# A change to a kernel

A Trainium2 kernel in raw Bass. Each change is traced through the code before it is run; then its result is given, and at the end why.

## The inputs

From the reference program:

~~~python
kernel_name = 'mk_flamingo_gated_d1_seqx_r4_84b567'
~~~

The reference program's inputs, by name, type and shape:

~~~text
x: float32 [32, 256, 256]
ctx_1024: float32 [32, 77, 256]
mask_BxS2_ik0: int32 [32, 77]
g_xattn: float32 [1]
g_ffn: float32 [1]
L0_xattn_Wq: float32 [256, 256]
L0_xattn_bq: float32 [256]
L0_xattn_Wk: float32 [256, 256]
L0_xattn_bk: float32 [256]
L0_xattn_Wv: float32 [256, 256]
L0_xattn_bv: float32 [256]
L0_xattn_Wfc: float32 [256, 256]
L0_xattn_bfc: float32 [256]
L0_ffn_gate_kernel: float32 [256, 8]
L0_ffn_w0_kernel: float32 [8, 256, 512]
L0_ffn_w1_kernel: float32 [8, 256, 512]
L0_ffn_wo_kernel: float32 [8, 512, 256]
~~~

## The kernel

This version passes the check below. Parts that the changes do not touch are left out, as marked.

~~~python
from contextlib import ExitStack
import concourse.bass as bass
from concourse import mybir
F32 = mybir.dt.float32
BF16 = mybir.dt.bfloat16
F32R = mybir.dt.float32r
I32 = mybir.dt.int32
U32 = mybir.dt.uint32
ALU = mybir.AluOpType
ACT = mybir.ActivationFunctionType
AX_X = mybir.AxisListType.X
P = 128
EPS = 1e-5
MASKED = -1e10
TOP_K = 2
ROW = 2
def flamingo_gated_layer(nc, x, ctx_in, mask, g_xattn, g_ffn, Wq, bq, Wk, bk, Wv, bv, Wfc, bfc,
                         gate_kernel, w0, w1, wo, out):
    B, S, D = x.shape
    K2 = ctx_in.shape[1]
    HD = 16
    H = D // HD
    QT = S // P
    NT = B * QT
    DC = D // P
    E, _, F = w0.shape
    FC = F // P
    scale = float(HD) ** -0.5
# ... lines 29 to 36 left out
    HK = H * K2
    CH = -(-HK // P)
# ... lines 39 to 41 left out
    REGION = NT + 1
    MOE_T = NT * TOP_K + E
    SPARE = MOE_T - NT * TOP_K + 1
    RW = D + ROW
    routed = nc.dram_tensor("routed_rows", [(E * REGION + SPARE) * P, RW], F32, kind="Internal").ap()
# ... lines 47 to 54 left out
    split_w = nc.dram_tensor("split_weights", [NQ, P, 2 * QW], F32, kind="Internal").ap()
    with ExitStack() as ctx, ExitStack() as attention:
        memory = ctx
        def sb(name, shape, dt=F32):
            return memory.enter_context(nc.sbuf_tensor(name, shape, dt))
        def ps(name, shape, dt=F32):
            return ctx.enter_context(nc.psum_tensor(name, shape, dt))
        def sem(name):
            return ctx.enter_context(nc.semaphore(name))
# ... lines 64 to 71 left out
        etT = sb("etT", [P, 2, 2, DC, P], F32R)
        hgT = sb("hgT", [P, 2, FC, P], F32R)
        memory = attention
# ... lines 75 to 82 stand in the diff
        gates = sb("gates", [P, 2])
        tanhg = sb("tanhg", [P, 2])
        upper = sb("upper", [P, P], BF16)
# ... lines 86 to 93 left out
        head_i = sb("head_i", [P, CH, H], I32)
        head_f = sb("head_f", [P, CH, H])
        head_lt = sb("head_lt", [P, CH, H])
        head_of = sb("head_of", [P, CH, 3])
        token_id = sb("token_id", [P, NT])
        token_i = sb("token_i", [P, NT], I32)
# ... lines 100 to 105 stand in the diff
        xb = sb("xb", [P, 2, QT, D])
# ... lines 107 to 113 stand in the diff
        qT = sb("qT", [P, 2, 2, DC, S], F32R)
        kT = sb("kT", [P, DC, K2])
# ... lines 116 to 119 left out
        vbd = sb("vbd", [P, 2, CH, 3, VW])
        prob = sb("prob", [P, 2, CH * P])
        probT = sb("probT", [P, CH, P])
# ... lines 123 to 129 stand in the diff
        ve1 = sb("ve1", [P, QT])
        rs1 = sb("rs1", [P, QT])
        neg1 = sb("neg1", [P, QT])
        shift1 = sb("shift1", [P, QT])
        st2 = sb("st2", [P, 6])
# ... lines 135 to 140 stand in the diff
        top = sb("top", [P, 8])
        topi = sb("topi", [P, 8], U32)
# ... lines 143 to 146 left out
        egap = sb("egap", [P, 1])
        wsum = sb("wsum", [P, 1])
        wrec = sb("wrec", [P, 1])
# ... lines 150 to 154 left out
        base_i = sb("base_i", [P, E], I32)
# ... lines 156 to 173 left out
        banks4 = ps("banks4", [P, 4, 512])
        psS, psK, psY = banks4[:, 0:3], banks4[:, 3], banks4[:, 3, D:2 * D]
        psT = ps("psT", [P, 512])
        psG = ps("psG", [P, 512])
        psA = ps("psA", [P, 512])
        psB = ps("psB", [P, 512])
        raw_in, const_in, mask_in, gates_in = sem("raw_in"), sem("const_in"), sem("mask_in"), sem("gates_in")
        raw_w, w_lo, w_hi, split_out, w_in = sem("raw_w"), sem("w_lo"), sem("w_hi"), sem("split_out"), sem("w_in")
        gate_in, moe_in, x_in, ctx_in_s = sem("gate_in"), sem("moe_in"), [sem("x_in0"), sem("x_in1")], [sem("ctx_in0"), sem("ctx_in1")]
        x1_out, pad_out, scattered = [sem("x1_out0"), sem("x1_out1")], sem("pad_out"), [sem(f"scattered{j}") for j in range(4)]
        iota_done, ident_done, dv_const, sel_done = sem("iota_done"), sem("ident_done"), sem("dv_const"), sem("sel_done")
        wT_ps, wT_sb, tanh_done, valid_done = sem("wT_ps"), sem("wT_sb"), sem("tanh_done"), sem("valid_done")
        stat1, mvar1, eps1, rstd1, xn_done = sem("stat1"), sem("mvar1"), sem("eps1"), sem("rstd1"), sem("xn_done")
# ... lines 187 to 194 stand in the diff
        oT_ps, oT_sb, y_ps, x1_done = sem("oT_ps"), sem("oT_sb"), sem("y_ps"), sem("x1_done")
        stat2, mvar2, eps2, rstd2, xn2_done = sem("stat2"), sem("mvar2"), sem("eps2"), sem("rstd2"), sem("xn2_done")
        n2T_ps, n2T_sb, g_ps, r_ps = sem("n2T_ps"), sem("n2T_sb"), sem("g_ps"), sem("r_ps")
        l_cp, l_max, l_idx, l_idf, l_oh, l_any, gap_done = (
            sem(n) for n in ("l_cp", "l_max", "l_idx", "l_idf", "l_oh", "l_any", "gap_done"))
        egap_done, w_sum, w_rec, w_one, w_done = (sem(n) for n in ("egap_done", "w_sum", "w_rec", "w_one", "w_done"))
        pos_done, base_done, pick_done, slotf_done, slot_done = (
            sem(n) for n in ("pos_done", "base_done", "pick_done", "slotf_done", "slot_done"))
        row_copy, row_id = sem("row_copy"), sem("row_id")
        passed = {e.engine: sem(f"passed{n}") for n, e in enumerate((nc.sync, nc.gpsimd, nc.vector))}
        tab, tab_done = sem("tab"), sem("tab_done")
        et_in, etT_ps, etT_hi, etT_lo, h0_ps, h1_ps = [sem("et_in0"), sem("et_in1")], sem("etT_ps"), sem("etT_hi"), sem("etT_lo"), sem("h0_ps"), sem("h1_ps")
        hs_done, hg_done, hgT_ps, hgT_hi, hgT_lo, ey_ps, ey_done, eid_done, added = (
            sem(n) for n in ("hs_done", "hg_done", "hgT_ps", "hgT_hi", "hgT_lo", "ey_ps", "ey_done", "eid_done", "added"))
        CONST_LOADS = 1 + 3 * 2
        N_IOTA, N_SEL = 8, 3
        UNR = 2
        LOOPS = B // UNR
        PEELED = 2
        def batches(eng, body):
# ... lines 215 to 219 left out
            for u in range(UNR):
                body(B - UNR + u, u, LOOPS - 1)
        def tiles(eng, body, n=MOE_T, unroll=4):
            for u in range(unroll):
                body(u, u, 0)
            with eng.Fori(1, n // unroll - 1) as it:
# ... lines 226 to 229 left out
        def known(v, least):
            return not isinstance(v, int) or v >= least
        def below(v, end):
            return not isinstance(v, int) or v < end
        def after(eng, *waits):
            for done, v in waits:
# ... lines 236 to 241 stand in the diff
            def load_batch(b, u):
                sp.dma_start(xb[:, u], x_t[b] if isinstance(b, int) else x_t[bass.ds(b, 1)].rearrange("o p t d -> p (o t) d")).then_inc(x_in[u], 16)
                sp.dma_start(cb[:, u], ctx_in[b] if isinstance(b, int) else ctx_in[bass.ds(b, 1)].rearrange("o k d -> k (o d)")).then_inc(ctx_in_s[u], 16)
            sp.dma_start(xb[:, 0], x_t[0]).then_inc(x_in[0], 16)
            sp.dma_start(cb[:, 0], ctx_in[0]).then_inc(ctx_in_s[0], 16)
            for n, w in enumerate((Wk, Wq, Wv, Wfc)):
                sp.dma_start(raw[:, n], w.rearrange("(c p) d -> p c d", p=P)).then_inc(raw_in, 16)
            load_batch(1, 1)
            sp.dma_start(mask_sb, mask.rearrange("b k -> (b k)").rearrange("(o n) -> o n", o=1).to_broadcast([P, B * K2])).then_inc(mask_in, 16)
# ... lines 251 to 256 stand in the diff
                    sp.dma_start(w_raw[:, n], rows_[bass.ds(q * P, P), :]).then_inc(raw_w, 16)
                rows_ = wo.rearrange("e k d -> (e k) d")
                src = rows_[bass.ds(q * 2 * P, 2 * P), :].rearrange("(o p) d -> p o d", o=2)
                sp.dma_start(w_raw[:, 2].rearrange("p (o d) -> p o d", o=2), src).then_inc(raw_w, 16)
            def store_piece(q):
                sp.wait_ge(w_lo, FR * (q + 1))
                dst = split_w[q] if isinstance(q, int) else split_w[bass.ds(q, 1)].rearrange("o p n -> p (o n)")
                sp.dma_start(dst, w_part[:].rearrange("p s r f -> p (s r f)").bitcast(F32)).then_inc(split_out, 16)
            def fetch_piece(q):
                if q:
                    sp.wait_ge(w_in, 16 * q)
                sp.dma_start(w_all[:, q].rearrange("p s r f -> p (s r f)").bitcast(F32), split_w[q]).then_inc(w_in, 16)
            load_piece(0)
            def store_x1(i, slot_):
                sp.wait_ge(x1_done, i + 1)
                dst = out[i * P:(i + 1) * P, :] if isinstance(i, int) else out[bass.ds(i * P, P), :]
                sp.dma_start(dst, x1[:, slot_]).then_inc(x1_out[slot_], 16)
            def batch(b, u, n):
                if below(b, B - 2):
                    after(sp, (xn_done, QT * (b + 1)))
                    after(sp, (xg_done, QT * (b + 1)))
                    after(sp, (ctxT_ps, b + 1))
# ... lines 279 to 282 left out
                if not below(b, B - UNR):
                    sp.wait_ge(split_out, 16 * (LOOPS - 1))
                    for q in range(u * DC, (u + 1) * DC):
                        fetch_piece(q)
                if u == 1:
                    store_piece(n)
                    if below(b, B - 1):
# ... lines 290 to 307 stand in the diff
        @block.gpsimd
        def _(gp):
# ... lines 310 to 312 left out
            with nc.allow_non_contiguous_dma(reason="biases, one word a partition"):
                for n, v in enumerate((bq, bk, bv)):
                    for a in range(DC):
                        gp.dma_start(bias[:, n, a:a + 1], v[a * P:(a + 1) * P].rearrange("(q o) -> q o", o=1)).then_inc(const_in, 16)
            gp.iota(head_i[:], [[P, CH], [-K2, H]], base=0, channel_multiplier=1).then_inc(iota_done, 1)
# ... lines 318 to 329 left out
            def rstd_1(b):
                after(gp, (mvar1, QT * (b + 1)))
                gp.tensor_scalar(ve1[:], mv1[:, :, 1], EPS, 1.0, ALU.add, ALU.mult).then_inc(eps1, 1)
                gp.tensor_scalar(neg1[:], mv1[:, :, 0], 0.0, -1.0, ALU.add, ALU.mult).then_inc(eps1, 1)
# ... lines 334 to 336 left out
                gp.tensor_tensor(rs1[:], ve1[:], half_neg[:], ALU.pow).then_inc(neg1_done, 1)
                gp.wait_ge(neg1_done, b + 1)
                gp.tensor_tensor(shift1[:], neg1[:], rs1[:], ALU.mult).then_inc(rstd1, 1)
            def spread_keys(b, u):
                after(gp, *([(s_ps, QT * (b - 1))] if known(b, 2) else []))
                gp.tensor_copy(mrow[:, u], masked[:, bass.ds(b * K2, K2)]).then_inc(mrow_done, 1)
                gp.wait_ge(k_sb, b + 1)
                for a, c in ((a, c) for a in range(2) for c in range(DC)):
                    gp.tensor_tensor(kbd[:, u, a, c], kT2[:, a, c].bitcast(F32).rearrange("p (o k) -> p o k", o=1).to_broadcast([P, HC, K2]),
                                     own[:].rearrange("p (h o) -> p h o", o=1).to_broadcast([P, HC, K2]), ALU.mult).then_inc(kbd_done, 1)
            def residual(b, u, n):
# ... lines 348 to 350 left out
                for t in range(QT):
                    gp.tensor_tensor(xg[:, u, t], xb[:, u, t], bfc_rows[:], ALU.add).then_inc(xg_done, 1)
            gp.wait_ge(dv_const, 2)
            rstd_1(0)
            rstd_1(1)
            spread_keys(0, 0)
            residual(0, 0, 0)
# ... lines 358 to 368 stand in the diff
                    gp.indirect_dma_start(out=routed, out_offset=bass.IndirectOffsetOnAxis(ap=slot[:, u4, k:k + 1], axis=0),
                                          in_=rows[:, u4, k, :], in_offset=None).then_inc(scattered[u4], 16)
            def split_low(q, r):
                after(gp, (w_hi, FR * q + r + 1))
                gp.tensor_tensor(w_part[:, 1, r], w_raw[:, r], w_part[:, 0, r].bitcast(F32), ALU.subtract).then_inc(w_lo, 1)
            def batch(b, u, n):
                more, more2 = below(b, B - 1), below(b, B - 2)
                for t in range(QT):
                    i = b * QT + t
                    u4 = u * QT + t
                    if t == 0 and more:
                        spread_keys(b + 1, 1 - u)
                    if known(i, 4):
                        scatter(i - 4, u4)
                    if t == 1 and more:
                        residual(b + 1, 1 - u, n + u)
                    if t == 0 and more2:
# ... lines 386 to 401 stand in the diff
                r = gp.value_load(tblk_i[0:1, bass.ds(t, 1)], min_val=0, max_val=E * REGION + SPARE - 1)
                gp.dma_start(et[:, u % 2], routed[bass.ds(r * P, P), :]).then_inc(et_in[u % 2], 16)
            def add_rows(t, u):
                after(gp, (ey_done, t + 1), (eid_done, 2 * (t + 1)), *([(added, 16 * t)] if known(t, 1) else []))
                gp.indirect_dma_start(out=out, out_offset=bass.IndirectOffsetOnAxis(ap=eid[:, u:u + 1], axis=0),
                                      in_=ey[:, u % 2, :], in_offset=None, compute_op=ALU.add).then_inc(added, 16)
            gp.wait_ge(tab_done, 1)
# ... lines 409 to 414 stand in the diff
                if known(t, 2):
                    add_rows(t - 2, (u - 2) % 4)
# ... lines 417 to 421 left out
            gp.wait_ge(added, 16 * MOE_T)
        @block.scalar
# ... lines 424 to 432 stand in the diff
                if known(b, 1):
                    act.wait_ge(v_nat, b)
                act.copy(ctxT[:].rearrange("p c k -> p (c k)"), psK[:, 0:DC * K2]).then_inc(ctxT_sb, 1)
            def norm_1(b, u):
                act.wait_ge(rstd1, b + 1)
                if known(b, 1):
                    act.wait_ge(xT_ps, b)
                for t in range(QT):
# ... lines 441 to 447 stand in the diff
                    act.activation(qT[:, u, 0, a], psA[:, a * S:(a + 1) * S], ACT.Identity, bias=bias[:, 0, a:a + 1]).then_inc(q_sb, 1)
            def t_evac(i, g):
# ... lines 450 to 452 left out
                    act.wait_ge(o_ps, i)
                act.copy(probT[:, c0:c1].rearrange("p c q -> p (c q)"), psT[:, 0:(c1 - c0) * P]).then_inc(t_sb, 1)
# ... lines 455 to 470 stand in the diff
                    act.wait_ge(split_out, 16 * q)
                act.copy(w_part[:, 0, r], w_raw[:, r]).then_inc(w_hi, 1)
            def copy_row(i, u4):
                act.wait_ge(xn2_done, i + 1)
                act.copy(rows[:, u4, 1, 0:D], rows[:, u4, 0, 0:D]).then_inc(row_copy, 1)
            def v_first(b):
                act.wait_ge(v_nat, b + 1)
                act.copy(vparts[:, 0], psA[0:K2, 0:D]).then_inc(v_part, 1)
# ... lines 479 to 487 left out
            def batch(b, u, n):
                more, more2 = below(b, B - 1), below(b, B - 2)
                for t in range(QT):
                    i = b * QT + t
                    u4 = u * QT + t
                    t_evac(i, 0)
# ... lines 494 to 499 stand in the diff
                        q_evac(b + 1, 1 - u)
                    t_evac(i, 2)
                    if t == 0 or more:
                        exp_scores(i + 1, 1 - t)
                    if t == 1 and more2:
                        norm_1(b + 2, u)
# ... lines 506 to 511 stand in the diff
                        x_evac(b + 2)
                    if t == 0 and more:
                        v_first(b + 1)
                    if t == 0 and more2:
                        ctx_evac(b + 2)
# ... lines 517 to 528 stand in the diff
            def silu(t, u):
                act.wait_ge(h0_ps, t + 1)
                if known(t, 1):
                    act.wait_ge(hgT_ps, t)
                act.activation(hs[:], banks4[:, u % 2], ACT.Silu).then_inc(hs_done, 1)
            def g_evac(t):
# ... lines 535 to 537 left out
                act.copy(hgT[:, 0].rearrange("p c q -> p (c q)"), psT[:]).then_inc(hgT_hi, 1)
            def y_evac(t, u):
# ... lines 540 to 542 left out
                act.activation(ey[:, u % 2], psB[:, 0:D], ACT.Copy, scale=ewt[:, u:u + 1]).then_inc(ey_done, 1)
# ... lines 544 to 554 left out
            y_evac(MOE_T - 1, 3)
        @block.vector
# ... lines 557 to 562 stand in the diff
            dve.memset(one_e[:], 1.0).then_inc(valid_done, 1)
            dve.wait_ge(iota_done, N_IOTA)
            dve.tensor_copy(pad_rows[:, D:D + 1], pad_i[:]).then_inc(valid_done, 1)
            dve.tensor_copy(token_id[:], token_i[:]).then_inc(valid_done, 1)
            dve.tensor_copy(expert_f[:], expert_i[:]).then_inc(valid_done, 1)
# ... lines 568 to 585 stand in the diff
            dve.tensor_scalar(valid[:], mask_sb, 0, None, ALU.not_equal).then_inc(valid_done, 1)
            dve.tensor_scalar(masked[:], mask_sb, 0, MASKED / scale, ALU.is_equal, ALU.mult).then_inc(valid_done, 1)
# ... lines 588 to 598 stand in the diff
                if known(b, 1):
                    dve.wait_ge(rstd1, b)
                for t in range(QT):
                    dve.bn_stats(st1[:, t], xb[:, u, t]).then_inc(stat1, 1)
# ... lines 603 to 621 stand in the diff
                    dve.wait_ge(kbd_done, 2 * DC * b)
                for a in range(DC):
                    dve.scalar_tensor_tensor(out=kT[:, a], in0=psK[:, a * K2:(a + 1) * K2], scalar=bias[:, 1, a:a + 1],
                                             in1=valid[:, bass.ds(b * K2, K2)], op0=ALU.add, op1=ALU.mult).then_inc(k_raw, 1)
                dve.wait_ge(k_raw, DC * (b + 1))
                dve.tensor_copy(kT2[:, 0], kT[:]).then_inc(k_hi, 1)
                dve.wait_ge(k_hi, b + 1)
                dve.tensor_tensor(kT2[:, 1], kT[:], kT2[:, 0].bitcast(F32), ALU.subtract).then_inc(k_sb, 1)
                dve.wait_ge(k_sb, b + 1)
            def v_split(b):
                dve.wait_ge(v_part, 3 * b + 1)
                dve.tensor_tensor(vrest[:], psA[0:K2, 0:D], vparts[:, 0], ALU.subtract).then_inc(v_rest, 1)
# ... lines 634 to 636 left out
                dve.tensor_tensor(vparts[:, 2], vrest[:], vparts[:, 1], ALU.subtract).then_inc(v_part, 1)
            def v_evac(b, u):
                dve.wait_ge(v_ps, b + 1)
                dve.tensor_tensor(vbd[:, u, :, :, 0:HD].rearrange("p c h d -> p (c h) d"),
                                  psA[:, 0:CH * 3 * HD].rearrange("p (n d) -> p n d", d=HD),
                                  head_of[:].rearrange("p c (h o) -> p (c h) o", o=1).to_broadcast([P, CH * 3, HD]), ALU.mult).then_inc(v_sb, 1)
            def softmax_shift(i, t):
# ... lines 644 to 650 left out
                for sv, h0, n, k in parts:
                    dve.tensor_tensor(prob[:, t, h0 * K2:(h0 + n * k) * K2].rearrange("p (n h k) -> p n h k", n=n, k=K2), sv,
                                      mx[:, t, h0:h0 + n * k].rearrange("p (n h o) -> p n h o", n=n, o=1).to_broadcast([P, n, k, K2]),
                                      ALU.subtract).then_inc(s_sub, 1)
            def o_norm(i):
                dve.wait_ge(o_ps, i + 1)
                ov = psB[:, 0:H * VW].rearrange("p (h d) -> p h d", d=VW)
                dve.reciprocal(rden[:], ov[:, :, HD]).then_inc(o_rec, 1)
                dve.wait_ge(o_rec, i + 1)
                dve.tensor_tensor(on[:].rearrange("p (h d) -> p h d", d=HD), ov[:, :, 0:HD],
                                  rden[:].rearrange("p (h o) -> p h o", o=1).to_broadcast([P, H, HD]), ALU.mult).then_inc(o_sb, 1)
            def residual_1(i, u, t, b):
                dve.wait_ge(y_ps, i + 1)
# ... lines 664 to 683 stand in the diff
                dve.max_index(topi[:], top[:], logit[:]).then_inc(l_idx, 1)
                if known(i, 1):
                    dve.wait_ge(egap_done, i)
                dve.tensor_tensor(gap[:], top[:, 1:2], top[:, 0:1], ALU.subtract).then_inc(gap_done, 1)
                dve.wait_ge(l_idx, i + 1)
# ... lines 689 to 692 left out
                dve.tensor_tensor(chosen_any[:], chosen[:, 0], chosen[:, 1], ALU.add).then_inc(l_any, 1)
            def free_rows(i):
                dve.wait_ge(r_ps, i + 1)
                dve.tensor_tensor(pos[:], psG[:, D + E:D + 2 * E], base[:], ALU.add).then_inc(pos_done, 1)
# ... lines 697 to 737 stand in the diff
                        k_evac(b + 1)
                    if t == 0 or more:
# ... lines 740 to 747 stand in the diff
                        stats_1(b + 2, u, n + 1)
                    o_norm(i)
# ... lines 750 to 752 left out
                        residual_1(i - 1, u if t else 1 - u, 1 - t, b if t else b - 1)
                    if known(i, 3):
# ... lines 755 to 772 stand in the diff
            steps = [0]
            def step(m):
                m.then_inc(tab, 1)
                steps[0] += 1
                dve.wait_ge(tab, steps[0])
            step(dve.tensor_copy(base_i[:], base[:]))
            step(dve.tensor_tensor(cnt_f[:], base[:], region0[:], ALU.subtract))
            step(dve.tensor_scalar(cnt_f[:], cnt_f[:], float(P - 1), None, ALU.add))
# ... lines 781 to 783 left out
            step(dve.tensor_tensor_scan(tend[:], one_e[:], nt_f[:], 0.0, ALU.mult, ALU.add))
            step(dve.tensor_scalar(skip[:], nt_f[:], -1.0, float(REGION), ALU.mult, ALU.add))
            step(dve.tensor_tensor(past[:], tile_f[:].rearrange("p (t o) -> p t o", o=1).to_broadcast([P, MOE_T, E]),
                                   tend[:].rearrange("p (o e) -> p o e", o=1).to_broadcast([P, MOE_T, E]), ALU.is_ge))
            step(dve.tensor_reduce(texp[:], past[:], AX_X, ALU.add))
# ... lines 789 to 794 left out
            dve.engine_nop().then_inc(tab_done, 1)
            def glu(t, u):
                dve.wait_ge(h1_ps, t + 1)
                dve.wait_ge(hs_done, t + 1)
                dve.tensor_tensor(hs[:], banks4[:, 2 + u % 2], hs[:], ALU.mult).then_inc(hg_done, 1)
            def g_low(t):
                dve.wait_ge(hgT_hi, t + 1)
                dve.tensor_tensor(hgT[:, 1].rearrange("p c q -> p (c q)"), psT[:], hgT[:, 0].rearrange("p c q -> p (c q)").bitcast(F32),
                                  ALU.subtract).then_inc(hgT_lo, 1)
            def e_low(t, u):
                dve.wait_ge(etT_hi, t + 1)
                dve.tensor_tensor(etT[:, u % 2, 1].rearrange("p c q -> p (c q)"), psG[:, 0:D],
                                  etT[:, u % 2, 0].rearrange("p c q -> p (c q)").bitcast(F32), ALU.subtract).then_inc(etT_lo, 1)
# ... lines 808 to 821 left out
        def _(pe):
            pe.wait_ge(ident_done, 2)
            pe.wait_ge(raw_in, 16 * 4)
            for n in range(4):
                for c in range(DC):
                    for o in range(DC):
# ... lines 828 to 834 stand in the diff
                    pe.wait_ge(k_raw, DC * b)
                for c in range(DC):
                    m = pe.transpose(psK[:, c * K2:(c + 1) * K2], cb[:, u, c * P:(c + 1) * P], ident[0:K2, 0:K2])
                m.then_inc(ctxT_ps, 1)
            def keys(b):
                pe.wait_ge(ctxT_sb, b + 1)
                for a in range(2):
                    for c in range(DC):
                        m = pe.matmul(psK[:, a * K2:(a + 1) * K2], wT["wk"][:, c, a * P:(a + 1) * P], ctxT[:, c], start=(c == 0), stop=(c == DC - 1))
                m.then_inc(k_ps, 1)
            def x_T(b):
# ... lines 846 to 848 left out
                for c in range(DC):
                    for t in range(QT):
                        m = pe.transpose(psA[:, c * S + t * P:c * S + (t + 1) * P], xn[:, t, c * P:(c + 1) * P], ident[:])
# ... lines 852 to 861 stand in the diff
                for c in range(DC):
                    m = pe.matmul(psA[0:K2, 0:D], ctxT[:, c], wT["wv"][:, c], start=(c == 0), stop=(c == DC - 1))
                m.then_inc(v_nat, 1)
            def flatten_values(b):
                pe.wait_ge(v_part, 3 * (b + 1))
                for j in range(CH):
                    s = P * j % K2
                    h = first_head[j]
                    for n in range(3):
                        m = pe.matmul(psA[:, j * 3 * HD:(j + 1) * 3 * HD], pick_key[:, s:s + P], vparts[:, n, h * HD:(h + 3) * HD], start=(n == 0), stop=(n == 2))
                m.then_inc(v_ps, 1)
            def scores(i, u, t, b):
                pe.wait_ge(q_lo, DC * (b + 1))
# ... lines 875 to 896 left out
            def attend(i, u, b, g):
# ... lines 898 to 902 left out
                for c in range(*T_GROUPS[g]):
                    h = first_head[c]
                    m = pe.matmul(psB[:, h * VW:(h + 3) * VW], probT[:, c], vbd[:, u, c].rearrange("p h d -> p (h d)"),
                                  start=(c == 0), stop=(c == CH - 1), skip_group_check=True)
                if g == 2:
                    m.then_inc(o_ps, 1)
            def o_T(i):
# ... lines 910 to 912 left out
                for c in range(DC):
                    m = pe.transpose(psY[:, c * P:(c + 1) * P], on[:, c * P:(c + 1) * P], ident[:])
# ... lines 915 to 923 stand in the diff
                if known(i, 1):
                    pe.wait_ge(base_done, i)
                for c in range(DC):
                    m = pe.transpose(psG[:, c * P:(c + 1) * P], rows[:, u4, 0, c * P:(c + 1) * P], ident[:])
                m.then_inc(n2T_ps, 1)
            def gate(i):
                pe.wait_ge(n2T_sb, i + 1)
                for c in range(DC):
                    m = pe.matmul(psG[:, D:D + E], xn2T[:, c], gate_sb[:, c], start=(c == 0), stop=(c == DC - 1))
                m.then_inc(g_ps, 1)
            def rank(i):
                pe.wait_ge(l_any, i + 1)
# ... lines 936 to 942 stand in the diff
            x_T(0)
            keys(0)
# ... lines 945 to 952 left out
            def batch(b, u, n):
                more, more2 = below(b, B - 1), below(b, B - 2)
                for t in range(QT):
                    i = b * QT + t
                    u4 = u * QT + t
# ... lines 958 to 960 left out
                    if t == 0:
                        if more:
                            pe.wait_ge(k_raw, DC * (b + 2))
# ... lines 964 to 1071 left out
def kernel(**inputs):
# ... lines 1073 to 1082 left out
    B, S, D = inputs["x"].shape
# ... lines 1084 to 1087 left out
~~~

## The check

Each version is built for the chip and then run in the instruction-level simulator with its race detector on. The run must end, and the outputs must be finite and agree with the reference within bounds. A version can fail by a data race, a semaphore race, a deadlock, NaN or inf, wrong values, a read of memory that it has not written, or a refusal by the build. The simulator fills memory that was never written with NaN and refuses most reads of bytes that still belong to an earlier tile.

## Change 1, to the kernel above

~~~diff
--- before.py
+++ after.py
@@ -75,8 +75,7 @@
         sb("early_weights", [P, EARLY * 2 * QW])
         w_raw = sb("w_raw", [P, FR, F])
         w_part = sb("w_part", [P, 2, FR, F], F32R)
-        wT = {n: sb(f"{n}T", [P, DC, D]) for n in ("wk", "wv")}
-        wT2 = {n: sb(f"{n}T", [P, 2, DC, D], F32R) for n in ("wq", "wfc")}
+        wT = {n: sb(f"{n}T", [P, DC, D]) for n in ("wk", "wq", "wv", "wfc")}
         gate_sb = sb("gate_sb", [P, DC, E])
         bias = sb("bias", [P, 3, DC])
         bfc_rows = sb("bfc_rows", [P, D])
@@ -100,6 +99,7 @@
         expert_i = sb("expert_i", [P, 2, E], I32)
         expert_f = sb("expert_f", [P, 2, E])
         half_neg = sb("half_neg", [P, 2])
+        neg_one = sb("neg_one", [P, 1])
         region0 = sb("region0", [P, E])
         pad_rows = sb("pad_rows", [P, RW])
         pad_i = sb("pad_i", [P, 1], I32)
@@ -107,7 +107,7 @@
         xg = sb("xg", [P, 2, QT, D])
         cb = sb("cb", [K2, 2, D])
         xn = sb("xn", [P, QT, D])
-        xnT = sb("xnT", [P, 2, DC, S], F32R)
+        xnT = sb("xnT", [P, DC, S])
         ctxT = sb("ctxT", [P, DC, K2])
         vparts = sb("vparts", [K2, 3, D], BF16)
         vrest = sb("vrest", [K2, D])
@@ -123,7 +123,7 @@
         mx = sb("mx", [P, 2, H])
         rden = sb("rden", [P, H])
         on = sb("on", [P, D])
-        onT = sb("onT", [P, 2, DC, P], F32R)
+        onT = sb("onT", [P, DC, P])
         x1 = sb("x1", [P, 2, D])
         st1 = sb("st1", [P, QT, 6])
         mv1 = sb("mv1", [P, QT, 2])
@@ -135,6 +135,8 @@
         mv2 = sb("mv2", [P, 2])
         ve2 = sb("ve2", [P, 1])
         rs2 = sb("rs2", [P, 1])
+        neg2 = sb("neg2", [P, 1])
+        shift2 = sb("shift2", [P, 1])
         rows = sb("rows", [P, 4, TOP_K, RW])
         xn2T = sb("xn2T", [P, DC, P])
         logit = sb("logit", [P, E])
@@ -187,8 +189,8 @@
         xg_done, kbd_done, mrow_done = sem("xg_done"), sem("kbd_done"), sem("mrow_done")
         ctxT_ps, ctxT_sb, xT_ps, xT_sb = sem("ctxT_ps"), sem("ctxT_sb"), sem("xT_ps"), sem("xT_sb")
         k_ps, k_sb, q_ps, q_sb, v_ps, v_sb = (sem(n) for n in ("k_ps", "k_sb", "q_ps", "q_sb", "v_ps", "v_sb"))
-        wT_lo, xT_lo, q_lo, k_raw, k_hi, oT_lo = (sem(n) for n in ("wT_lo", "xT_lo", "q_lo", "k_raw", "k_hi", "oT_lo"))
-        neg1_done = sem("neg1_done")
+        q_lo, k_raw, k_hi = sem("q_lo"), sem("k_raw"), sem("k_hi")
+        neg1_done, neg2_done = sem("neg1_done"), sem("neg2_done")
         v_nat, v_part, v_rest = sem("v_nat"), sem("v_part"), sem("v_rest")
         s_ps, s_max, s_sub, p_done = sem("s_ps"), sem("s_max"), sem("s_sub"), sem("p_done")
         t_ps, t_sb, o_ps, o_rec, o_sb = sem("t_ps"), sem("t_sb"), sem("o_ps"), sem("o_rec"), sem("o_sb")
@@ -236,6 +238,11 @@
                 eng.wait_ge(done, v)
             if waits:
                 eng.sem_inc(passed[eng.engine], 1)
+        def pad_experts(eng, experts):
+            eng.wait_ge(tab, 1)
+            for e in experts:
+                r = eng.value_load(base_i[0:1, e:e + 1], min_val=e * REGION * P, max_val=e * REGION * P + NT * P)
+                eng.dma_start(routed[bass.ds(r, P), :], pad_rows[:]).then_inc(pad_out, 16)
         block = ctx.enter_context(nc.Block())
         @block.sync
         def _(sp):
@@ -251,6 +258,10 @@
             sp.dma_start(gate_sb[:], gate_kernel.rearrange("(c p) e -> p c e", p=P)).then_inc(gate_in, 16)
             sp.wait_ge(dv_const, 1)
             sp.dma_start(out[NT * P:NT * P + P, :], pad_rows[:, 0:D]).then_inc(pad_out, 16)
+            sp.wait_ge(dv_const, 2)
+            for s in range(SPARE):
+                t0 = (E * REGION + s) * P
+                sp.dma_start(routed[t0:t0 + P, :], pad_rows[:]).then_inc(pad_out, 16)
             def load_piece(q):
                 for n, w in enumerate((w0, w1)):
                     rows_ = w.rearrange("e k f -> (e k) f")
@@ -290,18 +301,14 @@
                         load_piece(n + 1)
             batches(sp, batch)
             store_x1(NT - 1, 1)
-            sp.wait_ge(tab_done, 1)
-            for done in scattered:
-                sp.wait_ge(done, 32 * NT // 4)
-            for e in range(E):
-                r = sp.value_load(base_i[0:1, e:e + 1], min_val=e * REGION * P, max_val=e * REGION * P + NT * P)
-                sp.dma_start(routed[bass.ds(r, P), :], pad_rows[:]).then_inc(pad_out, 16)
-            for s in range(SPARE):
-                t0 = (E * REGION + s) * P
-                sp.dma_start(routed[t0:t0 + P, :], pad_rows[:]).then_inc(pad_out, 16)
+            pad_experts(sp, range(0, E, 2))
             sp.wait_ge(pad_out, 16 * (1 + E + SPARE))
             for done in x1_out:
                 sp.wait_ge(done, 16 * B)
+            for done in (*scattered, tab_done):
+                sp.wait_ge(done, 32 * NT // 4 if done is not tab_done else 1)
+            for done in et_in:
+                sp.wait_ge(done, 16)
             sp.wait_ge(split_out, 16 * NQ)
             for q in range(EARLY, NQ):
                 fetch_piece(q)
@@ -358,11 +365,25 @@
             def rstd_2(i):
                 after(gp, (mvar2, i + 1))
                 gp.tensor_scalar(ve2[:], mv2[:, 1:2], EPS, 1.0, ALU.add, ALU.mult).then_inc(eps2, 1)
-                gp.wait_ge(eps2, i + 1)
-                gp.tensor_tensor(rs2[:], ve2[:], half_neg[:, 0:1], ALU.pow).then_inc(rstd2, 1)
+                gp.tensor_scalar(neg2[:], mv2[:, 0:1], 0.0, -1.0, ALU.add, ALU.mult).then_inc(eps2, 1)
+                if known(i, 1):
+                    gp.wait_ge(xn2_done, i)
+                gp.wait_ge(eps2, 2 * (i + 1))
+                gp.tensor_tensor(rs2[:], ve2[:], half_neg[:, 0:1], ALU.pow).then_inc(neg2_done, 1)
+                gp.wait_ge(neg2_done, i + 1)
+                gp.tensor_tensor(shift2[:], neg2[:], rs2[:], ALU.mult).then_inc(rstd2, 1)
             def number_rows(i, u4):
                 after(gp, (xn2_done, i + 1))
                 gp.tensor_copy(rows[:, u4, :, D], token_id[:, bass.ds(i, 1)].to_broadcast([P, TOP_K])).then_inc(row_id, 1)
+            def weigh(i, u4):
+                after(gp, (egap_done, i + 1))
+                gp.tensor_scalar(wsum[:], egap[:], 1.0, 1.0, ALU.add, ALU.mult).then_inc(w_sum, 1)
+                gp.wait_ge(w_sum, i + 1)
+                gp.tensor_tensor(wrec[:], wsum[:], neg_one[:], ALU.pow).then_inc(w_rec, 1)
+                gp.wait_ge(w_rec, i + 1)
+                gp.tensor_tensor(rows[:, u4, 0, D + 1:D + 2], wrec[:], tanhg[:, 1:2], ALU.mult).then_inc(w_one, 1)
+                gp.wait_ge(w_one, i + 1)
+                gp.tensor_tensor(rows[:, u4, 1, D + 1:D + 2], rows[:, u4, 0, D + 1:D + 2], egap[:], ALU.mult).then_inc(w_done, 1)
             def scatter(i, u4):
                 after(gp, (slot_done, i + 1), (w_done, i + 1), (row_copy, i + 1), (row_id, i + 1))
                 for k in range(TOP_K):
@@ -386,16 +407,23 @@
                         rstd_1(b + 2)
                     if known(i, 2):
                         number_rows(i - 2, (u4 - 2) % 4)
+                    if known(i, 3):
+                        weigh(i - 3, (u4 - 3) % 4)
                     if known(i, 1):
                         rstd_2(i - 1)
                     if u4 < FR:
                         split_low(n, u4)
             batches(gp, batch)
+            weigh(NT - 3, 1)
             number_rows(NT - 2, 2)
             rstd_2(NT - 1)
+            scatter(NT - 4, 0)
+            scatter(NT - 3, 1)
+            weigh(NT - 2, 2)
+            scatter(NT - 2, 2)
             number_rows(NT - 1, 3)
-            for i in range(NT - 4, NT):
-                scatter(i, i % 4)
+            weigh(NT - 1, 3)
+            scatter(NT - 1, 3)
             def load_rows(t, u):
                 if known(t, 2):
                     after(gp, (etT_ps, t - 1), (eid_done, 2 * (t - 1)))
@@ -409,6 +437,8 @@
             for done in x1_out:
                 gp.wait_ge(done, 16 * B)
             gp.wait_ge(pad_out, 16 * (1 + E + SPARE))
+            for done in scattered:
+                gp.wait_ge(done, 32 * NT // 4)
             load_rows(0, 0)
             load_rows(1, 1)
             def tile(t, u, q):
@@ -424,9 +454,9 @@
         def _(act):
             act.wait_ge(gates_in, 32)
             act.activation(tanhg[:], gates[:], ACT.Tanh).then_inc(tanh_done, 1)
-            for n, dst in enumerate((wT["wk"][:], wT2["wq"][:, 0], wT["wv"][:], wT2["wfc"][:, 0])):
+            for n, name in enumerate(wT):
                 act.wait_ge(wT_ps, n + 1)
-                act.copy(dst.rearrange("p c d -> p (c d)"), banks4[:, n]).then_inc(wT_sb, 1)
+                act.copy(wT[name][:].rearrange("p c d -> p (c d)"), banks4[:, n]).then_inc(wT_sb, 1)
             act.wait_ge(const_in, 16 * CONST_LOADS)
             def ctx_evac(b):
                 act.wait_ge(ctxT_ps, b + 1)
@@ -441,7 +471,7 @@
                     act.activation(xn[:, t], xb[:, u, t], ACT.Identity, bias=shift1[:, t:t + 1], scale=rs1[:, t:t + 1]).then_inc(xn_done, 1)
             def x_evac(b):
                 act.wait_ge(xT_ps, b + 1)
-                act.copy(xnT[:, 0].rearrange("p c s -> p (c s)"), psA[:]).then_inc(xT_sb, 1)
+                act.copy(xnT[:].rearrange("p c s -> p (c s)"), psA[:]).then_inc(xT_sb, 1)
             def q_evac(b, u):
                 act.wait_ge(q_ps, b + 1)
                 for a in range(DC):
@@ -455,16 +485,28 @@
             def exp_scores(i, t):
                 act.wait_ge(s_sub, 2 * (i + 1))
                 act.activation(prob[:, t, 0:HK], prob[:, t, 0:HK], ACT.Exp, scale=scale).then_inc(p_done, 1)
+            def norm_2(i, t, u4, n):
+                act.wait_ge(rstd2, i + 1)
+                if known(n, 1):
+                    act.wait_ge(scattered[u4], 32 * n)
+                act.activation(rows[:, u4, 0, 0:D], x1[:, t], ACT.Identity, bias=shift2[:], scale=rs2[:]).then_inc(xn2_done, 1)
             def n2_evac(i):
                 act.wait_ge(n2T_ps, i + 1)
                 act.copy(xn2T[:].rearrange("p c q -> p (c q)"), psG[:, 0:D]).then_inc(n2T_sb, 1)
+            def l_evac(i):
+                act.wait_ge(g_ps, i + 1)
+                if known(i, 1):
+                    act.wait_ge(l_idx, i)
+                act.copy(logit[:], psG[:, D:D + E]).then_inc(l_cp, 1)
             def exp_gap(i):
                 act.wait_ge(gap_done, i + 1)
+                if known(i, 1):
+                    act.wait_ge(w_done, i)
                 act.activation(egap[:], gap[:], ACT.Exp).then_inc(egap_done, 1)
             def o_evac(i):
                 act.wait_ge(oT_ps, i + 1)
                 for c in range(DC):
-                    act.activation(onT[:, 0, c], psY[:, c * P:(c + 1) * P], ACT.Identity, bias=bias[:, 2, c:c + 1]).then_inc(oT_sb, 1)
+                    act.activation(onT[:, c], psY[:, c * P:(c + 1) * P], ACT.Identity, bias=bias[:, 2, c:c + 1]).then_inc(oT_sb, 1)
             def split_high(q, r):
                 act.wait_ge(raw_w, 16 * 3 * (q + 1))
                 if known(q, 1):
@@ -494,6 +536,8 @@
                     if known(i, 1):
                         o_evac(i - 1)
                     t_evac(i, 1)
+                    if known(i, 2):
+                        norm_2(i - 2, t, (u4 - 2) % 4, n if u4 >= 2 else n - 1)
                     if known(i, 3):
                         exp_gap(i - 3)
                     if t == 0 and more:
@@ -506,6 +550,8 @@
                     if known(i, 2):
                         n2_evac(i - 2)
                         copy_row(i - 2, (u4 - 2) % 4)
+                    if known(i, 2):
+                        l_evac(i - 2)
                     if u4 < FR:
                         split_high(n, u4)
                     if t == 1 and more2:
@@ -517,12 +563,17 @@
             batches(act, batch)
             o_evac(NT - 1)
             exp_gap(NT - 3)
+            norm_2(NT - 2, 0, 2, LOOPS - 1)
             n2_evac(NT - 2)
             copy_row(NT - 2, 2)
+            l_evac(NT - 2)
             exp_gap(NT - 2)
+            norm_2(NT - 1, 1, 3, LOOPS - 1)
             n2_evac(NT - 1)
             copy_row(NT - 1, 3)
+            l_evac(NT - 1)
             exp_gap(NT - 1)
+            pad_experts(act, range(1, E, 2))
             def e_evac(t, u):
                 act.wait_ge(etT_ps, t + 1)
                 act.copy(etT[:, u % 2, 0].rearrange("p c q -> p (c q)"), psG[:, 0:D]).then_inc(etT_hi, 1)
@@ -557,6 +608,7 @@
         def _(dve):
             dve.memset(pad_rows[:, 0:D], 0.0).then_inc(dv_const, 1)
             dve.memset(pad_rows[:, D + 1:D + 2], 0.0).then_inc(valid_done, 1)
+            dve.memset(neg_one[:], -1.0).then_inc(valid_done, 1)
             dve.memset(half_neg[:], -0.5).then_inc(valid_done, 1)
             dve.memset(ones[:], 1.0).then_inc(valid_done, 1)
             dve.memset(share[:], 1.0 / P).then_inc(valid_done, 1)
@@ -568,18 +620,18 @@
             dve.tensor_copy(tile_f[:], tile_i[:]).then_inc(valid_done, 1)
             dve.tensor_copy(head_f[:], head_i[:]).then_inc(valid_done, 1)
             dve.tensor_copy(own_f[:], own_i[:]).then_inc(valid_done, 1)
-            dve.wait_ge(valid_done, 11)
+            dve.wait_ge(valid_done, 12)
             dve.tensor_scalar(head_lt[:], head_f[:], K2 - 0.5, None, ALU.is_lt).then_inc(valid_done, 1)
             dve.tensor_scalar(own_lt[:], own_f[:], HD - 0.5, None, ALU.is_lt).then_inc(valid_done, 1)
             dve.tensor_scalar(region0[:], expert_f[:, 0], float(REGION * P), None, ALU.mult).then_inc(valid_done, 1)
             dve.tensor_scalar(base[:], expert_f[:, 0], float(REGION * P), None, ALU.mult).then_inc(valid_done, 1)
-            dve.wait_ge(valid_done, 15)
+            dve.wait_ge(valid_done, 16)
             dve.scalar_tensor_tensor(out=own[:], in0=own_f[:], scalar=-0.5, in1=own_lt[:], op0=ALU.is_gt, op1=ALU.mult).then_inc(valid_done, 1)
             dve.scalar_tensor_tensor(out=head_f[:], in0=head_f[:], scalar=-0.5, in1=head_lt[:], op0=ALU.is_gt, op1=ALU.mult).then_inc(valid_done, 1)
-            dve.wait_ge(valid_done, 17)
+            dve.wait_ge(valid_done, 18)
             for c in range(CH):
                 dve.tensor_copy(head_of[:, c], head_f[:, c, first_head[c]:first_head[c] + 3]).then_inc(valid_done, 1)
-            dve.wait_ge(valid_done, 17 + CH)
+            dve.wait_ge(valid_done, 18 + CH)
             for u in range(2):
                 dve.tensor_copy(vbd[:, u, :, :, HD], head_of[:]).then_inc(valid_done, 1)
             dve.wait_ge(mask_in, 16)
@@ -588,11 +640,11 @@
             dve.wait_ge(const_in, 16 * CONST_LOADS)
             dve.wait_ge(tanh_done, 1)
             dve.tensor_scalar(bfc_rows[:], bfc_rows[:], tanhg[:, 0:1], None, ALU.mult).then_inc(valid_done, 1)
-            dve.wait_ge(valid_done, 22 + CH)
+            dve.wait_ge(valid_done, 23 + CH)
             dve.memset(prob[:, :, HK:CH * P], 0.0).then_inc(valid_done, 1)
             dve.wait_ge(ident_done, 2)
             dve.tensor_copy(pick_key[:].rearrange("p (o k) -> p o k", o=3), ident[0:K2, 0:K2].rearrange("p (o k) -> p o k", o=1).to_broadcast([K2, 3, K2])).then_inc(valid_done, 1)
-            dve.wait_ge(valid_done, 24 + CH)
+            dve.wait_ge(valid_done, 25 + CH)
             dve.engine_nop().then_inc(dv_const, 1)
             def stats_1(b, u, n):
                 dve.wait_ge(x_in[u], 16 * (n + 1))
@@ -603,19 +655,12 @@
                 after(dve, (stat1, QT * (b + 1)))
                 for t in range(QT):
                     dve.bn_aggr(mv1[:, t], st1[:, t]).then_inc(mvar1, 1)
-            def x_low(b):
-                dve.wait_ge(xT_sb, b + 1)
-                dve.tensor_tensor(xnT[:, 1].rearrange("p c s -> p (c s)"), psA[:], xnT[:, 0].rearrange("p c s -> p (c s)").bitcast(F32), ALU.subtract).then_inc(xT_lo, 1)
             def biased_low(dst, ps_part, bias_part, high):
                 return dve.scalar_tensor_tensor(out=dst, in0=ps_part, scalar=bias_part, in1=high.bitcast(F32), op0=ALU.add, op1=ALU.subtract)
             def q_low(b, u):
                 dve.wait_ge(q_sb, DC * (b + 1))
                 for a in range(DC):
                     biased_low(qT[:, u, 1, a], psA[:, a * S:(a + 1) * S], bias[:, 0, a:a + 1], qT[:, u, 0, a]).then_inc(q_lo, 1)
-            def o_low(i):
-                dve.wait_ge(oT_sb, DC * (i + 1))
-                for c in range(DC):
-                    biased_low(onT[:, 1, c], psY[:, c * P:(c + 1) * P], bias[:, 2, c:c + 1], onT[:, 0, c]).then_inc(oT_lo, 1)
             def k_evac(b):
                 dve.wait_ge(k_ps, b + 1)
                 if known(b, 1):
@@ -664,20 +709,14 @@
                 dve.wait_ge(xg_done, QT * (b + 1))
                 if known(b, 1):
                     dve.wait_ge(x1_out[t], 16 * b)
+                if known(i, 2):
+                    dve.wait_ge(xn2_done, i - 1)
                 dve.scalar_tensor_tensor(out=x1[:, t], in0=psY, scalar=tanhg[:, 0:1], in1=xg[:, u, t], op0=ALU.mult, op1=ALU.add).then_inc(x1_done, 1)
                 dve.wait_ge(x1_done, i + 1)
                 dve.bn_stats(st2[:], x1[:, t]).then_inc(stat2, 1)
-                after(dve, (stat2, i + 1))
+                after(dve, (stat2, i + 1), *([(rstd2, i)] if known(i, 1) else []))
                 dve.bn_aggr(mv2[:], st2[:]).then_inc(mvar2, 1)
-            def norm_2(i, t, u4, n):
-                dve.wait_ge(rstd2, i + 1)
-                dve.wait_ge(mvar2, i + 1)
-                if known(n, 1):
-                    dve.wait_ge(scattered[u4], 32 * n)
-                dve.tensor_scalar(rows[:, u4, 0, 0:D], x1[:, t], mv2[:, 0:1], rs2[:, 0:1], ALU.subtract, ALU.mult).then_inc(xn2_done, 1)
             def choose(i):
-                dve.wait_ge(g_ps, i + 1)
-                dve.tensor_copy(logit[:], psG[:, D:D + E]).then_inc(l_cp, 1)
                 after(dve, (l_cp, i + 1))
                 dve.max(top[:], logit[:]).then_inc(l_max, 1)
                 after(dve, (l_max, i + 1))
@@ -697,41 +736,25 @@
                 dve.wait_ge(pos_done, i + 1)
                 dve.tensor_tensor(base[:], psG[:, D + 2 * E:D + 3 * E], base[:], ALU.add).then_inc(base_done, 1)
             def place(i, u4):
-                dve.wait_ge(egap_done, i + 1)
-                dve.tensor_scalar(wsum[:], egap[:], 1.0, None, ALU.add).then_inc(w_sum, 1)
                 dve.tensor_tensor(picked[:], chosen[:], pos[:].rearrange("p (o e) -> p o e", o=1).to_broadcast([P, TOP_K, E]), ALU.mult).then_inc(pick_done, 1)
-                dve.wait_ge(w_sum, i + 1)
-                dve.reciprocal(wrec[:], wsum[:]).then_inc(w_rec, 1)
                 dve.wait_ge(pick_done, i + 1)
                 dve.tensor_reduce(slotf[:], picked[:], AX_X, ALU.add).then_inc(slotf_done, 1)
-                dve.wait_ge(w_rec, i + 1)
-                dve.tensor_tensor(rows[:, u4, 0, D + 1:D + 2], wrec[:], tanhg[:, 1:2], ALU.mult).then_inc(w_one, 1)
                 dve.wait_ge(slotf_done, i + 1)
                 dve.tensor_copy(slot[:, u4], slotf[:]).then_inc(slot_done, 1)
-                dve.wait_ge(w_one, i + 1)
-                dve.tensor_tensor(rows[:, u4, 1, D + 1:D + 2], rows[:, u4, 0, D + 1:D + 2], egap[:], ALU.mult).then_inc(w_done, 1)
                 dve.wait_ge(base_done, i + 1)
             stats_1(0, 0, 0)
-            for name, n in (("wq", 1), ("wfc", 3)):
-                dve.wait_ge(wT_sb, n + 1)
-                high, low = (wT2[name][:, a].rearrange("p c d -> p (c d)") for a in range(2))
-                dve.tensor_tensor(low, banks4[:, n], high.bitcast(F32), ALU.subtract).then_inc(wT_lo, 1)
             stats_1(1, 1, 0)
-            x_low(0)
             k_evac(0)
             q_low(0, 0)
             v_split(0)
             v_evac(0, 0)
             softmax_shift(0, 0)
             k_evac(1)
-            x_low(1)
             def batch(b, u, n):
                 more, more2 = below(b, B - 1), below(b, B - 2)
                 for t in range(QT):
                     i = b * QT + t
                     u4 = u * QT + t
-                    if known(i, 2):
-                        norm_2(i - 2, t, (u4 - 2) % 4, n if u4 >= 2 else n - 1)
                     if known(i, 3):
                         free_rows(i - 3)
                     if t == 0 and known(b, 1) and more:
@@ -740,8 +763,6 @@
                         softmax_shift(i + 1, 1 - t)
                     if t == 1 and more:
                         v_split(b + 1)
-                    if known(i, 1):
-                        o_low(i - 1)
                     if t == 0 and more:
                         q_low(b + 1, 1 - u)
                     if t == 0 and more2:
@@ -755,18 +776,13 @@
                         place(i - 3, (u4 - 3) % 4)
                     if known(i, 2):
                         choose(i - 2)
-                    if t == 1 and more2:
-                        x_low(b + 2)
             batches(dve, batch)
-            o_low(NT - 1)
             free_rows(NT - 3)
             place(NT - 3, 1)
-            norm_2(NT - 2, 0, 2, LOOPS - 1)
             residual_1(NT - 1, 1, 1, B - 1)
             choose(NT - 2)
             free_rows(NT - 2)
             place(NT - 2, 2)
-            norm_2(NT - 1, 1, 3, LOOPS - 1)
             choose(NT - 1)
             free_rows(NT - 1)
             place(NT - 1, 3)
@@ -828,7 +844,6 @@
                         m = pe.transpose(banks4[:, n, (c * DC + o) * P:(c * DC + o + 1) * P], raw[:, n, o, c * P:(c + 1) * P], ident[:])
                 m.then_inc(wT_ps, 1)
             PARTS = ((0, 0), (0, 1), (1, 0))
-            STEPS = [(a, w, c) for a, w in PARTS for c in range(DC)]
             def ctx_T(b, u, n):
                 pe.wait_ge(ctx_in_s[u], 16 * (n + 1))
                 if known(b, 1):
@@ -852,10 +867,9 @@
                 m.then_inc(xT_ps, 1)
             def queries(b):
                 pe.wait_ge(xT_sb, b + 1)
-                pe.wait_ge(xT_lo, b + 1)
                 for a in range(DC):
-                    for j, (x_part, w_part_, c) in enumerate(STEPS):
-                        m = pe.matmul(psA[:, a * S:(a + 1) * S], wT2["wq"][:, w_part_, c, a * P:(a + 1) * P], xnT[:, x_part, c], start=(j == 0), stop=(j == len(STEPS) - 1))
+                    for c in range(DC):
+                        m = pe.matmul(psA[:, a * S:(a + 1) * S], wT["wq"][:, c, a * P:(a + 1) * P], xnT[:, c], start=(c == 0), stop=(c == DC - 1))
                 m.then_inc(q_ps, 1)
             def values(b):
                 pe.wait_ge(q_lo, DC * (b + 1))
@@ -915,9 +929,8 @@
                 m.then_inc(oT_ps, 1)
             def project(i):
                 pe.wait_ge(oT_sb, DC * (i + 1))
-                pe.wait_ge(oT_lo, DC * (i + 1))
-                for j, (o_part, w_part_, c) in enumerate(STEPS):
-                    m = pe.matmul(psY, onT[:, o_part, c], wT2["wfc"][:, w_part_, c], start=(j == 0), stop=(j == len(STEPS) - 1))
+                for c in range(DC):
+                    m = pe.matmul(psY, onT[:, c], wT["wfc"][:, c], start=(c == 0), stop=(c == DC - 1))
                 m.then_inc(y_ps, 1)
             def n2_T(i, u4):
                 pe.wait_ge(xn2_done, i + 1)
@@ -936,7 +949,6 @@
                 pe.matmul(psG[:, D + E:D + 2 * E], upper[:], chosen_any[:], start=True, stop=True)
                 pe.matmul(psG[:, D + 2 * E:D + 3 * E], ones[:], chosen_any[:], start=True, stop=True).then_inc(r_ps, 1)
             pe.wait_ge(wT_sb, 4)
-            pe.wait_ge(wT_lo, 2)
             pe.wait_ge(dv_const, 2)
             pe.wait_ge(gate_in, 16)
             ctx_T(0, 0, 0)
~~~

### Trace

1. The hunks in diff order.
   - `wT` covers four weights in F32 and `wT2` goes. `neg_one`, `neg2` and `shift2` are new. `xnT` and `onT` lose their high/low axis.
   - Semaphores `wT_lo`, `xT_lo`, `oT_lo` go and `neg2_done` arrives.
   - `pad_experts` is new. SP stores the `SPARE` pads early and even experts late. Its final waits gain `scattered`, `tab_done` and `et_in`.
   - Pool: `rstd_2` gains a negated mean and a shift, `weigh` is new, the tail is reordered, and `scattered` is waited before `load_rows`.
   - Activation: four weight copies, `norm_2`, `l_evac`, a `w_done` wait in `exp_gap`, and odd expert pads.
   - Vector: one more memset with higher `valid_done` thresholds. `x_low`, `o_low`, `norm_2`, the logit copy and the weight arithmetic go. `residual_1` has new waits.
   - PE: plain fp32 products in `queries` and `project`, without the low-part waits.

2. Do the `valid_done` thresholds fit? The increments before the first wait are memsets of the pad column, `neg_one`, `half_neg`, `ones`, `share`, `one_e` (6), and copies of the pad id, `token_id`, `expert_f`, `tile_f`, `head_f`, `own_f` (6). That gives 12. Four more give 16, two give 18, then CH. Two `vbd` copies, `valid`, `masked` and `bfc_rows` give 23+CH. The `prob` memset and `pick_key` give 25+CH. All match.

3. Weights: `enumerate(wT)` yields wk, wq, wv, wfc, the order of `(Wk, Wq, Wv, Wfc)` and of banks 0 to 3. PE holds at `pe.wait_ge(wT_sb, 4)`, so every Activation read of `banks4` ends before reuse, and Vector no longer reads there. Both operands of each product are F32, and `start=(c == 0)` opens each group.

4. Could `queries` overwrite psA under a reader? Its only reader of x^T is now `x_evac`, and `pe.wait_ge(xT_sb, b + 1)` covers it. `x_evac(b)` rewriting `xnT` waits `xT_ps`, issued after `queries(b-1)`. The Trainium skill states that matmuls complete in program order, so that is safe. `onT` follows the same pattern through `oT_ps`.

5. The removed `oT_lo` wait also implied that earlier Vector work had ended. Could `project` write psY in bank 3 while `k_evac` reads psK in that bank? The Trainium skill on PSUM makes that a collision. The PE batch prints `pe.wait_ge(k_raw, DC * (b + 2))` at t==0, which covers the psK reads of `k_evac(b+1)`. The placement of the following calls, and the waits at the head of `scores`, `o_T` and `x_T`, are left out. No printed line shows a loss, but this is residual risk.

6. `norm_2` on Activation reads `x1[:, t]`, `rs2`, `shift2`. For i=2, `residual_1(2)` rewrites x1 slot 0 after `xn2_done >= 1`, which is the end of `norm_2(0)`. For i=3 it waits 2, the end of `norm_2(1)` on slot 1. `rs2` and `shift2` are rewritten by `rstd_2(i)` after `gp.wait_ge(xn2_done, i)`. `ve2` and `neg2` are written before that wait. However, `mvar2 >= i+1` follows Vector's `(rstd2, i)`, so the previous pow and shift have finished. The same wait protects `mv2`. `eps2` counts two a tile and is waited at `2 * (i + 1)`. The formula is x·r + (−m·r), which is correct.

7. Logits: `l_evac(i)` waits `g_ps`, and `l_idx >= i` frees `logit` from `max_index(i-1)`. PE `rank(i)` writes psG only after `l_any`, which descends from `l_cp`, so Activation has finished reading the bank. `n2_T(i)` waits `base_done >= i`, so Vector has finished too.

8. `weigh(i)`: `egap` is rewritten after `w_done >= i`, the last read of `weigh(i-1)`. That chain also protects `wsum` and `wrec`. Each dependent Pool operation waits on its producer. `neg_one` precedes `dv_const` 2, which Pool waits on, and `tanhg` precedes it through `tanh_done`. All operands are in SBUF, as Pool requires. The `rows` weight word at slot i%4 could collide with `scatter(i-4)`. `norm_2(i)` waited on `scattered[u4] >= 32n`, and the path xn2, n2T, gate, `l_cp`, `gap_done`, `egap_done` carries that to `weigh`. `slot`, written in `place`, inherits it through `l_cp`.

9. Cycle search at middle tile i=8 (b=4, t=0). Activation `norm_2(6)` needs `rstd2` 7 from Pool tile 7. `exp_gap(5)` needs `gap_done` 6 from Vector tile 7 and `w_done` 5 from `weigh(4)` at Pool tile 7. Pool `weigh(5)` needs that `exp_gap(5)`, then `rstd_2(7)` needs `mvar2` 8. Vector `residual_1(7)` needs `xn2_done` 6 and `rstd2` 7, both from tile 7. Vector `choose(6)` needs `l_evac(6)` of this tile, which needs `g_ps` 7. No cycle appears among these three.

10. A new edge involves PE: Activation now blocks at `l_evac(i-2)` before `x_evac`, `v_first` and `ctx_evac`. If PE issued `gate(i-2)` behind a consumer of those, there would be a deadlock. The PE call order is left out. `v_split(b+1)`, which consumes `v_first`, sits at t==1 on Vector while `v_first` is at t==0. So flattening belongs to the next tile, which makes the cycle unlikely.

11. Tail. Pool `weigh(NT-3)` uses `exp_gap(NT-3)`, whose `w_done` NT-3 comes from the loop. `number_rows(NT-2)` needs `norm_2(NT-2)`, which has `rstd2` NT-1 from the loop. `rstd_2(NT-1)` needs `residual_1(NT-1)`, which needs `xn2_done` NT-2 and `rstd2` NT-1, both met. `weigh(NT-2)` needs `choose(NT-2)`, fed by `l_evac(NT-2)`. `norm_2(NT-1)` needs `scattered[3]` from `scatter(NT-5)`, issued in the loop. Each ends.

12. Early `SPARE` pads read all of `pad_rows`. `dv_const` 2 follows the id and weight columns, and none of its visible producers waits on later SP work. Expert pads no longer wait for the scatters: is that a DRAM race? Pads cover [base_e, base_e + P) and scattered rows lie below base_e. `REGION = NT + 1` keeps the pad inside its region. The two scatters of one tile already run unordered into `routed`, in disjoint rows, so whole-tensor overlap is not what the detector judges by. Pool reads `routed` only after the full `pad_out` and all `scattered`.

13. `base_i`: `tab >= 1` follows its copy, and only Vector raises `tab`, one awaited step at a time. `pad_out` totals 1+SPARE+E and every wait asks for the full total, so increments from two queues cannot satisfy it early. `range(0, E, 2)` and `range(1, E, 2)` partition the experts.

14. SP's late `fetch_piece` may overwrite attention memory. `pad_out` ends the pad reads and Activation's value loads. `scattered` ends `rows` and `egap` use and the engines' use of `x1`, and `x1_out` ends the stores that read `x1`. `tab_done` ends Vector's. `et_in[0] >= 16`: the second load there waits `etT_ps`, after PE consumed the first, so the wait is unambiguous. `load_rows(0)` and `load_rows(1)` need no late fetch, so there is no cycle.

15. Weighing: no printed line yields a fault. The riskiest new access is the unordered pad store beside the scatters, closed by the disjoint rows [base_e, base_e + P). The remaining doubt is PE's unseen issue order against `l_evac` and the loss of `oT_lo`. The forecast is that the version passes.

Verdict before the run: it passes the check (chance of passing: 83 in 100).

### Result

The version passed the check.

## Why change 1 passed

A near version deadlocked:

~~~text
DeadlockException: Deadlock detected!
simulate(): machine quiescent with 6 timeline(s) still parked — deadlock:
  Core 0: ACT waits for PL, PL waits for ACT.
  The program has branches, so an instruction said to be still to come may never run.
  Core 0: ACT is stuck at I-2247 (Activation, kernel.py:495): w_done (Sem189) is 61 and must be >= 62. PL I-1194 (TensorTensor, kernel.py:381) would add 1, but comes 12 instructions after I-1173, where PL is stuck; 2 more instructions would add to it.
[cut]
~~~

From that version to this one (the hunks that bear on the fault; 5 others are left out):

~~~diff
--- before.py
+++ after.py
@@ -410,11 +415,14 @@
                         split_low(n, u4)
             batches(gp, batch)
+            weigh(NT - 3, 1)
             number_rows(NT - 2, 2)
             rstd_2(NT - 1)
+            scatter(NT - 4, 0)
+            scatter(NT - 3, 1)
+            weigh(NT - 2, 2)
+            scatter(NT - 2, 2)
             number_rows(NT - 1, 3)
-            scatter(NT - 4, 0)
-            for i in range(NT - 3, NT):
-                weigh(i, i % 4)
-                scatter(i, i % 4)
+            weigh(NT - 1, 3)
+            scatter(NT - 1, 3)
             def load_rows(t, u):
                 if known(t, 2):
~~~

The fragile place is the Pool tail. Activation runs `exp_gap(NT - 2)` before `norm_2(NT - 1, 1, 3, LOOPS - 1)`. The first waits `w_done` at NT-2, and the second supplies the last `xn2_done`, which `number_rows(NT - 1, 3)` awaits.

The loop's Pool calls reach only `weigh(NT - 4)`, so they leave `w_done` at NT-3. The message shows 61 where 62 is needed, so NT is 64.

In the near version `number_rows(NT-1, 3)` stood ahead of every tail `weigh`. Pool, likely at that call's `xn2_done` wait (the message gives I-1173 but not its semaphore), waited for Activation. Activation at I-2247 waited for I-1194 behind it, the last multiply of `weigh(NT - 3)`.

Here `weigh(NT - 3, 1)` comes first after `batches(gp, batch)`. It raises `w_done` to 62, `exp_gap(NT - 2)` passes, and `norm_2(NT - 1)` releases the later `number_rows(NT - 1, 3)`.

The deciding rule comes from the code and the message: on in-order queues an increment must not stand behind a wait that depends on it. The kernel before the change had the weight arithmetic in Vector's `place` and no `w_done` wait in `exp_gap`, so this loop did not exist.

The trace in hindsight. The forecast was right. Step 11 decided it: it walked the new tail and found the waits it named met. It left one edge unstated, though: `exp_gap(NT - 2)` waits `w_done` NT-2 ahead of `norm_2(NT - 1)`, so `weigh(NT - 3)` must precede `number_rows(NT - 1, 3)`. That is exactly the near version's loop, and step 15 named the pad store as the riskiest place instead.

Steps 5 and 10 rested on the left-out PE order, step 10 ending in a guess, "makes the cycle unlikely". The pass settles for the simulator that no deadlock or reported race appeared there. A chip was not run.

To carry over. When work moves to another in-order queue and gains a wait back from its consumer, walk the drained tail of both queues. Confirm that each increment is issued before any wait that depends on it.
